# A change to a kernel

A Trainium2 kernel in Tile for eight cores. Each change is traced through the code before it is run; then its result is given, and at the end why.

## The inputs

From the reference program:

~~~python
kernel_name = 'mk_xattn_ffn_d1_seqx_r2_f5041a'
~~~

The reference program's inputs, by name, type and shape, before any split over the cores:

~~~text
x: bfloat16 [64, 512, 512]
ctx_1024: bfloat16 [64, 77, 512]
L0_xattn_Wq: bfloat16 [512, 16, 32]
L0_xattn_Wk: bfloat16 [512, 4, 32]
L0_xattn_Wv: bfloat16 [512, 4, 32]
L0_xattn_Wo: bfloat16 [32, 512]
L0_ffn_weight: bfloat16 [512, 512]
L0_ffn_bias: bfloat16 [512]
~~~

## The kernel

This version passes the check below.

~~~python
import numpy as np
import ml_dtypes
from contextlib import ExitStack
from concourse import mybir, bass
from concourse.libnrt import get_dma_mask_from_physical, PhysicalAddress, logical_to_physical_core_id
F = mybir.ActivationFunctionType
A = mybir.AluOpType
AX = mybir.AxisListType
E = mybir.EngineType
bf = mybir.dt.bfloat16
f16 = mybir.dt.float16
f32 = mybir.dt.float32
NB = 8
NSLOT = 5
NTOK = 77
OFF = 1536.0
CRED = 2
NPIECE = [4, 4, 4, 2, 1]
RD_LO, RD_HI = 1e-18, 1e18
LN127 = float(np.log(127.0))
def input_shard_spec():
    return {
        "x": (("core_a", "core_b", "hbm"), None, None),
        "ctx_1024": (("core_a", "core_b", "hbm"), None, None),
    }
def _tables():
    d = 32
    inv = 1.0 / 10000.0 ** (np.arange(0, d, 2, dtype=np.float32) / d)
    def tab(pos):
        ang = pos[None, :].astype(np.float32) * inv[:, None].astype(np.float32)
        ang = np.repeat(ang, 2, axis=0)
        ang = np.tile(ang, (4, 1))
        return np.cos(ang).astype(np.float32), np.sin(ang).astype(np.float32)
    pos = np.array([4 * p + j for j in range(4) for p in range(128)])
    cq, sq = tab(pos)
    ck, sk = tab(np.arange(NTOK))
    return np.concatenate([cq, sq], 1), np.concatenate([ck, sk], 1)
def kernel(tc, ins, outs):
    nc = tc.nc
    out = outs[0]
    x, ctx = ins["x"], ins["ctx_1024"]
    Wq, Wk, Wv, Wo = (ins["L0_xattn_" + n] for n in ("Wq", "Wk", "Wv", "Wo"))
    Wf, bias_in = ins["L0_ffn_weight"], ins["L0_ffn_bias"]
    V, S_, T, G, SY = nc.vector, nc.scalar, nc.tensor, nc.gpsimd, nc.sync
    tq, tk = _tables()
    d_tq = nc.inline_tensor(tq.astype(ml_dtypes.bfloat16), name="d_tq")
    d_tk = nc.inline_tensor(tk, name="d_tk")
    d_idb = nc.inline_tensor(np.eye(128, dtype=ml_dtypes.bfloat16), name="d_idb")
    d_id = nc.inline_tensor(np.eye(128, dtype=np.float32), name="d_id")
    inv_sqrt = 1.0 / np.sqrt(32.0)
    nc.scalar.preload_act_table_set("natural_log_exp_and_others")
    with ExitStack() as es:
        cp = es.enter_context(tc.sbuf_pool(name="c", bufs=1))
        pp = es.enter_context(tc.psum_pool(name="ps", bufs=1))
        p1s = es.enter_context(ExitStack())
        p1 = p1s.enter_context(tc.sbuf_pool(name="p1", bufs=1))
        wp = p1s.enter_context(tc.sbuf_pool(name="w", bufs=2))
        def aux(shape, dt=f32):
            return pp.tile(shape, dt, tag="fill", name="aux", bufs=1)
        def ps(shape, dt=f32, tag="ps"):
            return pp.tile(shape, dt, tag=tag, name="ps", bufs=2)
        xts = {}
        def load_x(b):
            t = wp.tile([128, 4, 512], bf, name="xin", bufs=4)
            SY.dma_start(out=t[:], in_=x[b].rearrange("(p j) e -> p j e", j=4))
            xts[b] = t
        idb = cp.tile([128, 128], bf, name="idb")
        SY.dma_start(out=idb[:], in_=d_idb[:, :])
        load_x(0)
        ctxs = p1.tile([128, 5, 512], bf, name="ctxs")
        cf = ctx.rearrange("b a e -> (b a) e")
        SY.dma_start(out=ctxs[:, 0:3, :], in_=cf[0:384].rearrange("(t p) e -> p t e", p=128))
        wk = p1.tile([128, 4, 4, 32], bf, name="wk")
        SY.dma_start(out=wk[:], in_=Wk.rearrange("(c p) h d -> p c h d", p=128))
        wq = p1.tile([128, 4, 4, 4, 32], bf, name="wq")
        SY.dma_start(out=wq[:].rearrange("p c k g d -> p c (k g d)"),
                     in_=Wq.rearrange("(c p) h d -> p c (h d)", p=128))
        tabk = p1.tile([128, 2, NTOK], f32, name="tabk")
        SY.dma_start(out=tabk[:].rearrange("p a n -> p (a n)"), in_=d_tk[:, :])
        tabb = p1.tile([128, 2, 512], bf, name="tabb")
        SY.dma_start(out=tabb[:].rearrange("p a n -> p (a n)"), in_=d_tq[:, :])
        load_x(1)
        wv = p1.tile([128, 4, 128], bf, name="wv")
        SY.dma_start(out=wv[:], in_=Wv.rearrange("(c p) h d -> p c (h d)", p=128))
        wo = p1.tile([128, 512], bf, name="wo")
        for h in range(4):
            SY.dma_start(out=wo[32 * h:32 * h + 32, :], in_=Wo[:, :])
        load_x(2)
        SY.dma_start(out=ctxs[:, 3, :], in_=cf[384:512])
        SY.dma_start(out=ctxs[0:104, 4, :], in_=cf[512:616])
        load_x(3)
        idf = cp.tile([128, 128], f32, name="idf")
        SY.dma_start(out=idf[:], in_=d_id[:, :])
        lrow = cp.tile([97, 128], bf, name="lrow")
        rrow = cp.tile([97, 512], bf, name="rrow")
        G.memset(lrow[:], 0.0)
        G.memset(rrow[:], 0.0)
        G.memset(lrow[0:1, :], OFF)
        G.memset(lrow[32:33, :], OFF)
        SY.dma_start(out=rrow[64:65, :], in_=bias_in.rearrange("(o n) -> o n", o=1))
        eps = cp.tile([128, 1], f32, name="eps")
        offt = cp.tile([128, 1], f32, name="offt")
        zero = cp.tile([128, 1], f32, name="zero")
        V.memset(zero[:], 0.0)
        idh = cp.tile([128, 128], f16, name="idh")
        G.tensor_copy(idh[:], idf[:])
        ones = cp.tile([128, 128], f32, name="ones")
        G.memset(ones[:], 1.0)
        v1 = p1.tile([NTOK, NB, 4, 33], bf, name="v1")
        G.memset(v1[:, :, :, 32:33], 1.0)
        wkp = p1.tile([128, 4, 4, 16, 2], bf, name="wkp")
        wkv = wk[:].rearrange("p c h (i t) -> p (c h i) t", t=2)
        wkpv = wkp[:].rearrange("p c h i t -> p (c h i) t")
        wqa = p1.tile([128, 4, 4, 32], f32, name="wqa")
        wqb = p1.tile([128, 4, 4, 32], f32, name="wqb")
        wqs = p1.tile([128, 4, 128], bf, name="wqs")
        xh = [cp.tile([128, 4, 512], bf, name=f"xh{b}") for b in range(NB)]
        mv = cp.tile([128, NB, 4, 2], f32, name="mv")
        lnv = cp.tile([128, NB, 4], f32, name="lnv")
        rstd = cp.tile([128, NB, 4], f32, name="rstd")
        negm = p1.tile([128, NB, 4], f32, name="negm")
        def bn(b, j):
            st = wp.tile([128, 6], f32, name="st", bufs=8)
            V.bn_stats(st[:], xts[b][:, j, :])
            V.bn_aggr(mv[:, b, j, :], st[:])
        def rstd_(b, part=False):
            S_.activation(lnv[:, b, :], mv[:, b, :, 1], F.Ln, bias=eps[:])
            S_.activation(rstd[:, b, :], lnv[:, b, :], F.Exp, scale=-0.5)
            n = 2 if part else 4
            V.tensor_scalar(negm[:, b, 0:n], mv[:, b, 0:n, 0], -1.0, None, A.mult)
        nmrs = cp.tile([128, NB, 4], f32, name="nmrs")
        def nmr_(b):
            V.tensor_tensor(nmrs[:, b, :], negm[:, b, :], rstd[:, b, :], A.mult)
        s12 = cp.tile([128, NB, 2, 4], f32, name="s12")
        def act_mean(b, js):
            for j in js:
                jk = wp.tile([128, 512], bf, name="jk", bufs=2)
                S_.activation(jk[:], xts[b][:, j, :], F.Identity, accum_out=s12[:, b, 0, j:j + 1])
            sl = slice(js[0], js[-1] + 1)
            V.tensor_scalar(mv[:, b, sl, 0], s12[:, b, 0, sl], 1.0 / 512, None, A.mult)
            V.tensor_scalar(negm[:, b, sl], s12[:, b, 0, sl], -1.0 / 512, None, A.mult)
        def act_var(b, js):
            for j in js:
                jk = wp.tile([128, 512], bf, name="jk", bufs=2)
                S_.activation(jk[:], xts[b][:, j, :], F.Square, bias=negm[:, b, j:j + 1], accum_out=s12[:, b, 1, j:j + 1])
            sl = slice(js[0], js[-1] + 1)
            V.tensor_scalar(mv[:, b, sl, 1], s12[:, b, 1, sl], 1.0 / 512, None, A.mult)
        def xhat(b, j, eng):
            if eng is S_:
                S_.activation(xh[b][:, j, :], xts[b][:, j, :], F.Identity, bias=nmrs[:, b, j:j + 1], scale=rstd[:, b, j:j + 1])
                return
            eng.tensor_scalar(xh[b][:, j, :], xts[b][:, j, :], negm[:, b, j:j + 1], rstd[:, b, j:j + 1], A.add, A.mult)
        ctxT = [p1.tile([128, 4, 384], bf, name="ctxT0"), p1.tile([128, 4, 308], bf, name="ctxT1")]
        kc = [p1.tile([128, 308], bf, name=f"kc{i}") for i in range(2)]
        ks = [p1.tile([128, 308], bf, name=f"ks{i}") for i in range(2)]
        ck = tabk[:, 0:1, :].broadcast_to([128, 4, NTOK])
        sk = tabk[:, 1:2, :].broadcast_to([128, 4, NTOK])
        wkpf = wkp[:].rearrange("p c h i t -> p c (h i t)")
        wkf = wk[:].rearrange("p c h d -> p c (h d)")
        def ctx_T(hf, cs_):
            for c in cs_:
                if hf == 0:
                    pt = ps([128, 384], bf)
                    for t in range(3):
                        T.transpose(pt[:, 128 * t:128 * t + 128], ctxs[:, t, 128 * c:128 * c + 128], idb[:])
                    S_.copy(ctxT[0][:, c, :], pt[:])
                else:
                    pt = aux([128, 2, 128], bf)
                    T.transpose(pt[:, 0, :], ctxs[:, 3, 128 * c:128 * c + 128], idb[:])
                    T.transpose(pt[:, 1, 0:104], ctxs[0:104, 4, 128 * c:128 * c + 128], idb[0:104, 0:104])
                    G.tensor_copy(ctxT[1][:, c, 0:76], ctxT[0][:, c, 308:384])
                    V.tensor_copy(ctxT[1][:, c, 76:308], pt[:].rearrange("p u t -> p (u t)")[:, 0:232])
        kts = {}
        def kproj_mm(hf, u):
            if u == 0:
                t1 = wp.tile([128, 4, 4, NTOK], bf, name="kt", bufs=1)
                kts[hf] = t1
            w_ = (wkf, wkpf)[u]
            kp = aux([128, 4, NTOK])
            for c in range(4):
                T.matmul(kp[:].rearrange("p b a -> p (b a)"), w_[:, c, :], ctxT[hf][:, c, 0:308], start=c == 0, stop=c == 3)
            kts[hf, u] = kp
        def kproj_rope(hf, u):
            kp, t1 = kts[hf, u], kts[hf]
            if hf == 1:
                kb = wp.tile([128, 4, NTOK], bf, name="kb", bufs=2)
                S_.copy(kb[:], kp[:])
                G.tensor_tensor(t1[:, 2 * u], kb[:], ck, A.mult)
                G.tensor_tensor(t1[:, 2 * u + 1], kb[:], sk, A.mult)
                if u == 1:
                    G.tensor_tensor(kc[hf][:].rearrange("p (b a) -> p b a", b=4), t1[:, 0], t1[:, 3], A.add)
                    G.tensor_tensor(ks[hf][:].rearrange("p (b a) -> p b a", b=4), t1[:, 1], t1[:, 2], A.subtract)
                return
            V.tensor_tensor(t1[:, 2 * u], kp[:], ck, A.mult)
            V.tensor_tensor(t1[:, 2 * u + 1], kp[:], sk, A.mult)
            if u == 1:
                V.tensor_tensor(kc[hf][:].rearrange("p (b a) -> p b a", b=4), t1[:, 0], t1[:, 3], A.add)
                V.tensor_tensor(ks[hf][:].rearrange("p (b a) -> p b a", b=4), t1[:, 1], t1[:, 2], A.subtract)
        def vproj(hf):
            vp = aux([NTOK, 4, 128])
            for bb in range(4):
                for c in range(4):
                    T.matmul(vp[:, bb, :], ctxT[hf][:, c, NTOK * bb:NTOK * bb + NTOK], wv[:, c, :], start=c == 0, stop=c == 3)
            S_.copy(v1[:, 4 * hf:4 * hf + 4, :, 0:32], vp[:].rearrange("p b (h d) -> p b h d", h=4))
        wbar4 = cp.tile([128, 1], bf, name="wbar4")
        woc = cp.tile([128, 512], bf, name="woc")
        def out_proj():
            wosum = p1.tile([128, 1], f32, name="wosum")
            wbar = p1.tile([128, 1], f32, name="wbar")
            S_.activation(woc[:], wo[:], F.Identity, accum_out=wosum[:])
            V.tensor_scalar(wbar[:], wosum[:], -0.25 / 512, None, A.mult)
            V.tensor_scalar(wbar4[:], wosum[:], 0.25 / 512, None, A.mult)
            S_.activation(woc[:], wo[:], F.Identity, bias=wbar[:], scale=0.25)
        oT = [cp.tile([128, 512], bf, name=f"oT{b}") for b in range(NB)]
        ymax = cp.tile([128, NB * 4], f32, name="ymax")
        ssq = cp.tile([128, NB * 4], f32, name="ssq")
        mu = cp.tile([128, NB, 4], f32, name="mu")
        def ymm(b, j):
            yp = pp.tile([128, 512], f32, tag="y", name="yp", bufs=2)
            T.matmul(yp[:], idb[:], xh[b][:, j, :], start=True, stop=False)
            T.matmul(yp[:], oT[b][:, 128 * j:128 * j + 128], woc[:], start=False, stop=True)
            return yp
        st_ = {}
        def filler(src, n):
            fill = aux([128, 256])
            with tc.high_priority(offset=-100000):
                for _ in range(n):
                    T.matmul(fill[:], idb[:], src, start=True, stop=True)
        def x_T(b, jj):
            if jj == 0:
                xT = wp.tile([128, 4, 4, 128], bf, name="xT", bufs=3)
                st_["xT", b] = xT
            pt = ps([128, 2, 4, 128], bf)
            for u in range(2):
                for c in range(4):
                    T.transpose(pt[:, u, c, :], xh[b][:, 2 * jj + u, 128 * c:128 * c + 128], idb[:])
            st_["xTp", b, jj] = pt
        def x_ev(b, jj, eng):
            pt, xT = st_["xTp", b, jj], st_["xT", b]
            dst = xT[:, :, 2 * jj:2 * jj + 2, :].rearrange("p c u t -> p u c t")
            if eng is S_:
                S_.copy(dst, pt[:])
            else:
                V.tensor_copy(dst, pt[:])
        def q_mm(b):
            xT = st_["xT", b]
            qp = ps([128, 512])
            for c in range(4):
                T.matmul(qp[:], wqs[:, c, :], xT[:, c].rearrange("p j t -> p (j t)"), start=c == 0, stop=c == 3)
            st_["qp", b] = qp
        def q_ev(b):
            qb = wp.tile([128, 512], bf, name="qb")
            S_.copy(qb[:], st_["qp", b][:])
            st_["qb", b] = qb
        def rope(b, eng):
            src = st_["qb", b] if ("qb", b) in st_ else st_["qp", b]
            qc = wp.tile([128, 512], bf, name="qc", bufs=3)
            qs = wp.tile([128, 512], bf, name="qs", bufs=3)
            eng.tensor_tensor(qc[:], src[:], tabb[:, 0, :], A.mult)
            eng.tensor_tensor(qs[:], src[:], tabb[:, 1, :], A.mult)
            st_["q", b] = (qc, qs)
        def score(b, hh):
            if hh == 0:
                P = wp.tile([NTOK, 4, 512], bf, name="P", bufs=3)
                st_["P", b] = P
            P = st_["P", b]
            qc, qs = st_["q", b]
            ksl = slice(NTOK * (b % 4), NTOK * (b % 4) + NTOK)
            sps = {}
            for h in hh, hh + 1:
                sp = sps[h] = pp.tile([NTOK, 512], f32, tag="s", name="sp", bufs=2)
                T.matmul(sp[:], kc[b // 4][32 * h:32 * h + 32, ksl], qc[32 * h:32 * h + 32, :], start=True, stop=False)
            for h in hh, hh + 1:
                T.matmul(sps[h][:], ks[b // 4][32 * h:32 * h + 32, ksl], qs[32 * h:32 * h + 32, :], start=False, stop=True)
            st_["sps", b, hh] = sps
        def expo(b, h):
            S_.activation(st_["P", b][:, h, :], st_["sps", b, h // 2 * 2][h][:], F.Exp, scale=inv_sqrt)
        def attv(b, k):
            P = st_["P", b]
            if k == 0:
                ot = wp.tile([128, 4, 128], bf, name="ot")
                st_["ot", b] = ot
            ot = st_["ot", b]
            av = pp.tile([128, 8, 33], f32, tag="av", name="av", bufs=1)
            for j in range(2):
                for h in range(4):
                    T.matmul(av[:, 4 * j + h, :], P[:, h, 256 * k + 128 * j:256 * k + 128 * j + 128], v1[:, b, h, :], start=True, stop=True)
            st_["av", b, k] = av
        rdall = p1.tile([128, NB, 4, 4], f32, name="rdall")
        def norm(b, k):
            for _ in norm_steps(b, k):
                pass
        def o_T(b):
            op = ps([128, 512], bf)
            for j in range(4):
                T.transpose(op[:, 128 * j:128 * j + 128], st_["ot", b][:, j, :], idb[:])
            st_["op", b] = op
        def oT_ev(b):
            V.tensor_copy(oT[b][:], st_["op", b][:])
        def ystat(b, j):
            if j == 0:
                y2 = wp.tile([128, 4, 512], bf, name="y2", bufs=3)
                st_["y2", b] = y2
            st_["yp", b, j] = ymm(b, j)
        def ysq(b, j):
            S_.activation(st_["y2", b][:, j, :], st_["yp", b, j][:], F.Square, accum_out=ssq[:, 4 * b + j:4 * b + j + 1])
        def ytree(b, part=2):
            y2 = st_["y2", b]
            for n in (256, 128, 64, 32)[:1] if part == 0 else (128, 64, 32) if part == 1 else (256, 128, 64, 32):
                V.tensor_tensor(y2[:, :, 0:n], y2[:, :, 0:n], y2[:, :, n:2 * n], A.max)
            if part > 0:
                V.tensor_reduce(ymax[:, 4 * b:4 * b + 4], y2[:, :, 0:32], AX.X, A.max)
        def norm_steps(b, k):
            av, ot = st_["av", b, k], st_["ot", b]
            rd = rdall[:, b, 2 * k:2 * k + 2, :]
            V.reciprocal(rd.rearrange("p u h -> p (u h)"), av[:, :, 32])
            yield
            rd2 = wp.tile([128, 2, 4], f32, name="rd2")
            V.tensor_tensor(rd2[:], rd, rstd[:, b, 2 * k:2 * k + 2].unsqueeze(2).broadcast_to([128, 2, 4]), A.mult)
            yield
            V.tensor_tensor(ot[:, 2 * k:2 * k + 2, :].rearrange("p u (h d) -> p (u h) d", h=4), av[:, :, 0:32],
                            rd2[:].rearrange("p u h -> p (u h)").unsqueeze(2).broadcast_to([128, 8, 32]), A.mult)
            yield
        def omean(b):
            mp = aux([128, 4])
            for j in range(4):
                T.matmul(mp[:, j:j + 1], oT[b][:, 128 * j:128 * j + 128], wbar4[:], start=True, stop=True)
            S_.copy(mu[:, b, :], mp[:])
        chk = p1.tile([128, NB, 16], f32, name="chk")
        ok = p1.tile([128, 2], f32, name="ok")
        def guard(b0, b1, k):
            r = rdall[:, b0:b1].rearrange("p b u h -> p b (u h)")
            V.tensor_scalar(chk[:, b0:b1], r, RD_LO, None, A.is_ge)
            V.scalar_tensor_tensor(chk[:, b0:b1], r, RD_HI, chk[:, b0:b1], A.is_le, A.mult)
            V.tensor_reduce(ok[:, k:k + 1], chk[:, b0:b1], AX.XY, A.min)
        def guard_flag():
            ok1 = p1.tile([128, 1], f32, name="ok1")
            V.tensor_tensor(ok1[:], ok[:, 0:1], ok[:, 1:2], A.mult)
            fp_ = aux([1, 128])
            T.transpose(fp_[:], ok1[:], idf[:])
            flag = p1.tile([1, 1], mybir.dt.int32, name="flag")
            V.tensor_reduce(flag[:], fp_[:], AX.X, A.min)
            return flag
        def exact(b):
            for k in 0, 1:
                x_T(b, k)
                x_ev(b, k, V)
            q_mm(b)
            q_ev(b)
            rope(b, V)
            qc, qs = st_["q", b]
            P = wp.tile([NTOK, 4, 512], bf, name="P", bufs=3)
            st_["P", b] = P
            ksl = slice(NTOK * (b % 4), NTOK * (b % 4) + NTOK)
            for j in range(4):
                jt = slice(128 * j, 128 * j + 128)
                sp = pp.tile([128, 4, NTOK], f32, tag="s", name="se", bufs=2)
                for h in range(4):
                    hs_ = slice(32 * h, 32 * h + 32)
                    T.matmul(sp[:, h, :], qc[hs_, jt], kc[b // 4][hs_, ksl], start=True, stop=False)
                    T.matmul(sp[:, h, :], qs[hs_, jt], ks[b // 4][hs_, ksl], start=False, stop=True)
                rm = wp.tile([128, 4], f32, name="rm")
                V.tensor_reduce(rm[:], sp[:], AX.X, A.max)
                df = wp.tile([128, 4, NTOK], f32, name="df", bufs=1)
                V.tensor_tensor(df[:], sp[:], rm[:].unsqueeze(2).broadcast_to([128, 4, NTOK]), A.subtract)
                pe = wp.tile([128, 4, NTOK], bf, name="pe", bufs=1)
                S_.activation(pe[:], df[:], F.Exp, scale=inv_sqrt)
                pt = ps([NTOK, 4, 128], bf)
                for h in range(4):
                    T.transpose(pt[:, h, :], pe[:, h, :], idb[:])
                V.tensor_copy(P[:, :, jt], pt[:])
            for k in 0, 1:
                attv(b, k)
                norm(b, k)
            o_T(b)
            oT_ev(b)
            for j in range(4):
                ystat(b, j)
                ysq(b, j)
            ytree(b)
            omean(b)
        wt = cp.tile([128, 4, 512], bf, name="wt")
        ws = cp.tile([128, 1], f32, name="ws")
        rws = cp.tile([128, 1], f32, name="rws")
        wff = {}
        def ffn_a():
            wab = p1.tile([128, 512], bf, name="wab")
            acc = p1.tile([128, 4], f32, name="acc")
            wff["acc"] = acc
            for k in range(4):
                S_.activation(wab[:], st_["wf"][:, k, :], F.Abs, accum_out=acc[:, k:k + 1])
        def ffn_b():
            acc1 = p1.tile([128, 1], f32, name="acc1")
            V.tensor_reduce(acc1[:], wff["acc"][:], AX.X, A.add)
            sp = aux([128, 1])
            T.matmul(sp[:], ones[:], acc1[:], start=True, stop=True)
            V.tensor_scalar(ws[:], sp[:], 1.0 / 262144, None, A.mult)
            V.reciprocal(rws[:], ws[:])
            thr = p1.tile([128, 2], f32, name="thr")
            V.tensor_scalar(thr[:, 0:1], ws[:], 0.5, None, A.mult)
            V.tensor_scalar(thr[:, 1:2], ws[:], -0.5, None, A.mult)
            wff["thr"] = thr
            wff["ta"] = p1.tile([128, 4, 512], bf, name="ta")
            wff["tb"] = p1.tile([128, 4, 512], bf, name="tb")
        def ffn_c(k):
            ta, tb, thr = wff["ta"], wff["tb"], wff["thr"]
            V.tensor_scalar(ta[:, k, :], st_["wf"][:, k, :], thr[:, 0:1], None, A.is_gt)
            V.tensor_scalar(tb[:, k, :], st_["wf"][:, k, :], thr[:, 1:2], None, A.is_lt)
            V.tensor_tensor(ta[:, k, :], ta[:, k, :], tb[:, k, :], A.subtract)
        def ffn_d(kc_):
            pt = aux([128, 512], bf)
            for oc in range(4):
                T.transpose(pt[:, 128 * oc:128 * oc + 128], wff["ta"][:, oc, 128 * kc_:128 * kc_ + 128], idb[:])
            V.tensor_copy(wt[:, kc_, :], pt[:])
        def ffn_e():
            onesb = p1.tile([128, 1], bf, name="onesb")
            G.memset(onesb[:], 1.0)
            sp2 = aux([1, 512])
            for kc_ in range(4):
                T.matmul(sp2[:], onesb[:], wt[:, kc_, :], start=kc_ == 0, stop=kc_ == 3)
            csum = p1.tile([1, 512], f32, name="csum")
            V.tensor_scalar(csum[:], sp2[:], -1.0, None, A.mult)
            V.tensor_copy(rrow[0:1, :], csum[:])
            lo = p1.tile([1, 512], bf, name="lo")
            V.tensor_tensor(lo[:], csum[:], rrow[0:1, :], A.subtract)
            V.tensor_copy(rrow[32:33, :], lo[:])
        zt = p1.tile([128, 256], bf, name="zt")
        V.memset(zt[:], 0.0)
        ms = es.enter_context(ExitStack())
        ms.enter_context(tc.manual_schedule(engines={E.PE, E.Activation, E.DVE, E.Pool}))
        def filler(n):
            fill = aux([128, 256])
            for _ in range(n):
                T.matmul(fill[:], zt[:, 0:128], zt[:], start=True, stop=True)
        V.memset(eps[:], 1e-5)
        V.memset(offt[:], OFF)
        G.tensor_scalar(wkpv[:, :, 0:1], wkv[:, :, 1:2], -1.0, 0.0, A.mult, A.add)
        G.tensor_copy(wkpv[:, :, 1:2], wkv[:, :, 0:1])
        G.tensor_tensor(wqa[:], wq[:, :, :, 0, :], wq[:, :, :, 1, :], A.add)
        def yfill(n, src=None):
            fl = pp.tile([128, 256], f32, tag="y", name="fl", bufs=2)
            with tc.high_priority(offset=-150):
                for _ in range(n):
                    T.matmul(fl[:], zt[:, 0:128], zt[:] if src is None else src, start=True, stop=True)
        def reload(b):
            if b + 4 < NB:
                load_x(b + 4)
            elif b + 4 == NB:
                wf = wp.tile([128, 4, 512], bf, tag="xin", name="wf", bufs=4)
                SY.dma_start(out=wf[:], in_=Wf.rearrange("(c p) k -> p c k", p=128))
                st_["wf"] = wf
        def run(*fs):
            for f in fs:
                if f is not None:
                    f()
        def nsteps(b, k):
            g_ = norm_steps(b, k) if 0 <= b < NB else None
            return [(lambda: next(g_)) if g_ is not None else None] * 3
        G.tensor_tensor(wqb[:], wq[:, :, :, 2, :], wq[:, :, :, 3, :], A.add)
        filler(14)
        for j in range(4):
            bn(0, j)
        ctx_T(0, [0, 1])
        rstd_(0)
        nmr_(0)
        ctx_T(0, [2, 3])
        xhat(0, 0, V)
        xhat(0, 1, V)
        xhat(0, 2, S_)
        xhat(0, 3, S_)
        reload(0)
        kproj_mm(0, 0)
        x_T(0, 0)
        x_ev(0, 0, S_)
        kproj_rope(0, 0)
        bn(1, 0)
        x_T(0, 1)
        x_ev(0, 1, V)
        V.tensor_tensor(wqs[:].rearrange("p c (h d) -> p c h d", h=4), wqa[:], wqb[:], A.add)
        kproj_mm(0, 1)
        act_mean(1, [2, 3])
        q_mm(0)
        kproj_rope(0, 1)
        act_var(1, [2, 3])
        q_ev(0)
        rope(0, V)
        vproj(0)
        ms.close()
        yfill(8)
        bn(1, 1)
        rstd_(1, True)
        nmr_(1)
        for j in range(4):
            xhat(1, j, (G, G, S_, S_)[j])
        reload(1)
        for i in range(NB):
            hs, hv, hy, ht = i < NB, 0 <= i - 1 < NB, 0 <= i - 2 < NB, i - 3 >= 0
            hx, hb = i + 2 < NB, i + 3 < NB
            if i > 0 and i + 1 < NB:
                q_ev(i + 1)
            if hs:
                score(i, 0)
            if ht:
                ytree(i - 3, 0)
            if hs:
                expo(i, 0)
                expo(i, 1)
            if i == 0:
                for k in 0, 1:
                    x_T(1, k)
                    x_ev(1, k, (S_, V)[k])
                q_mm(1)
                q_ev(1)
                rope(1, V)
                out_proj()
                for j in range(4):
                    bn(2, j)
                rstd_(2)
                nmr_(2)
            if i + 2 < NB:
                for j in range(4):
                    xhat(i + 2, j, S_ if i == 0 and j >= 2 else G)
                reload(i + 2)
            if i > 0 and i + 1 < NB:
                rope(i + 1, G)
            n0, n1 = nsteps(i - 1, 0), nsteps(i - 1, 1)
            if hv:
                attv(i - 1, 0)
            run(n0[0])
            if hb:
                bn(i + 3, 0)
            run(n0[1])
            if hb:
                bn(i + 3, 1)
            run(n0[2])
            if ht:
                ytree(i - 3, 1)
            if hy:
                ystat(i - 2, 0)
                ysq(i - 2, 0)
            if hs:
                score(i, 2)
                expo(i, 2)
                expo(i, 3)
            if hy:
                ystat(i - 2, 1)
                ysq(i - 2, 1)
            if hx:
                x_T(i + 2, 0)
                x_ev(i + 2, 0, S_)
            if hv:
                attv(i - 1, 1)
            run(n1[0])
            if hb:
                bn(i + 3, 2)
            run(n1[1])
            if hb:
                bn(i + 3, 3)
                rstd_(i + 3)
            run(n1[2])
            if hy:
                ystat(i - 2, 2)
                ysq(i - 2, 2)
            if hx:
                x_T(i + 2, 1)
                x_ev(i + 2, 1, V)
            if hy:
                ystat(i - 2, 3)
                ysq(i - 2, 3)
            if hv:
                o_T(i - 1)
                oT_ev(i - 1)
            if hx:
                q_mm(i + 2)
            if hv:
                omean(i - 1)
            if i < 2:
                yfill(14)
            if i == 0:
                ctx_T(1, [0, 1, 2, 3])
            if i == 1:
                kproj_mm(1, 0)
                kproj_rope(1, 0)
            if i == 2:
                kproj_mm(1, 1)
                kproj_rope(1, 1)
                vproj(1)
            if i == 5:
                ffn_a()
                ffn_b()
            if i == 6:
                for k in range(4):
                    ffn_c(k)
        L = NB - 1
        attv(L, 0)
        norm(L, 0)
        ystat(L - 1, 0)
        ysq(L - 1, 0)
        guard(0, L, 0)
        attv(L, 1)
        norm(L, 1)
        guard(L, NB, 1)
        flag = guard_flag()
        ytree(L - 2)
        ystat(L - 1, 1)
        ysq(L - 1, 1)
        o_T(L)
        oT_ev(L)
        for j in 2, 3:
            ystat(L - 1, j)
            ysq(L - 1, j)
        for j in range(4):
            ystat(L, j)
            ysq(L, j)
            V.tensor_reduce(ymax[:, 4 * L + j:4 * L + j + 1], st_["yp", L, j][:], AX.X, A.max, apply_absolute_value=True)
        V.tensor_tensor(ymax[:, 4 * L:], ymax[:, 4 * L:], ymax[:, 4 * L:], A.mult)
        ytree(L - 1)
        omean(L)
        for k in range(4):
            ffn_d(k)
        ffn_e()
        safe = nc.values_load(flag[0:1, 0:1], min_val=0, max_val=1)
        with tc.If(safe == 0):
            for b in range(NB):
                exact(b)
        every = cp.tile([1, 8, 1], f32, name="every")
        var2 = cp.tile([128, 32], f32, name="var2")
        std = cp.tile([128, NB, 4], f32, name="std")
        stdf = std[:].rearrange("p b j -> p (b j)")
        rstdf = rstd[:].rearrange("p b j -> p (b j)")
        S_.activation(std[:], lnv[:], F.Exp, scale=0.5)
        rs2 = cp.tile([128, 32], f32, name="rs2")
        V.tensor_tensor(rs2[:], rstdf, rstdf, A.mult)
        V.tensor_scalar(rs2[:], rs2[:], 1e-5, None, A.mult)
        mu1 = cp.tile([128, 32], f32, name="mu1")
        V.tensor_tensor(mu1[:], mu[:].rearrange("p b j -> p (b j)"), stdf, A.mult)
        V.tensor_tensor(mu1[:], mu1[:], mv[:, :, :, 0].rearrange("p b j -> p (b j)"), A.add)
        V.scalar_tensor_tensor(var2[:], ssq[:], 1.0 / 512, rs2[:], A.mult, A.add)
        rv2 = cp.tile([128, 32], f32, name="rv2")
        V.reciprocal(rv2[:], var2[:])
        am = cp.tile([128, 32], f32, name="am")
        V.tensor_tensor(am[:], ymax[:], rv2[:], A.mult)
        am1 = cp.tile([128, 1], f32, name="am1")
        V.tensor_reduce(am1[:], am[:], AX.X, A.max)
        tp = ps([1, 128])
        T.transpose(tp[:], am1[:], idf[:])
        mine = cp.tile([1, 1], f32, name="mine")
        V.tensor_reduce(mine[:], tp[:], AX.X, A.max)
        def p2r(t):
            b, j = t // 4, t % 4
            yp = ymm(b, j)
            r = cp.tile([128, 512], bf, name="r", bufs=4)
            S_.activation(r[:], yp[:], F.Identity, bias=mu1[:, t:t + 1], scale=stdf[:, t:t + 1])
            st_["p2", t] = [yp, r]
        def p2q(t):
            q16 = cp.tile([128, 512], f16, name="q16", bufs=3)
            S_.activation(q16[:], st_["p2", t][0][:], F.Identity, bias=offt[:], scale=g[:, t:t + 1])
            st_["p2", t][0] = q16
        m_all = cp.tile([1, 1], f32, name="m_all")
        lnv2 = cp.tile([128, 32], f32, name="lnv2")
        S_.activation(lnv2[:], var2[:], F.Ln)
        for t in range(2):
            p2r(t)
        p1s.close()
        p2 = es.enter_context(tc.sbuf_pool(name="p2", bufs=1, reuse_waits="tile"))
        land = [[p2.tile([128, 7, 2048 // n], bf, name=f"land{s}_{j}") for j in range(n)] for s, n in enumerate(NPIECE)]
        with tc.collective(replica_groups=[list(range(8))], shared_outs=[every[:]], sems=1) as cc:
            cc.remote_dma_broadcast_einops(every[:], mine[:], remote_sem=cc.sems[0], repeat="R p f -> S p R f")
            cc.wait_inc(cc.sems[0], 16, acquire=[every[:]])
        with tc.collective(replica_groups=[list(range(8))], shared_outs=[l[:] for s in land for l in s],
                           sems=sum(NPIECE) + 2 * (NB - NSLOT)) as cc:
            V.tensor_reduce(m_all[:], every[:].rearrange("p r f -> p (r f)"), AX.X, A.max)
            mb = ps([128, 1])
            T.matmul(mb[:], ones[0:1, :], m_all[:], start=True, stop=True)
            lnm = cp.tile([128, 1], f32, name="lnm")
            S_.activation(lnm[:], mb[:], F.Ln)
            hb = cp.tile([128, 1], f32, name="hb")
            V.tensor_scalar(hb[:], lnm[:], -0.5, LN127, A.mult, A.add)
            g = cp.tile([128, 32], f32, name="g")
            S_.activation(g[:], lnv2[:], F.Exp, bias=hb[:], scale=-0.5)
            isc = cp.tile([128, 2], f32, name="isc")
            S_.activation(isc[:, 0:1], hb[:], F.Exp, scale=-1.0)
            S_.activation(isc[:, 1:2], hb[:], F.Exp)
            cs = cp.tile([128, 1], f32, name="cs")
            V.tensor_tensor(cs[:], isc[:, 0:1], ws[:], A.mult)
            V.scalar_tensor_tensor(lrow[64:65, :], ones[64:65, :], isc[64:65, 1:2], rws[64:65, 0:1].broadcast_to([1, 128]), A.mult, A.mult)
            def p2b(t):
                q16, r = st_["p2", t]
                qp = ps([128, 4, 128], f16)
                for c in range(4):
                    T.transpose(qp[:, c, :], q16[:, 128 * c:128 * c + 128], idh[:])
                qT = cp.tile([128, 4, 128], f16, name="qT", bufs=3)
                V.tensor_scalar(qT[:], qp[:], OFF + 127, OFF - 128, A.min, A.max)
                st_["qT", t] = qT
            def p2c(t):
                b, j = t // 4, t % 4
                qT = st_["qT", t]
                fp = pp.tile([128, 512], f32, tag="s", name="fp", bufs=2)
                for c in range(4):
                    T.matmul(fp[:], qT[:, c, :], wt[:, c, :], start=c == 0, stop=False)
                T.matmul(fp[:], lrow[:], rrow[:], start=False, stop=True)
                V.scalar_tensor_tensor(stg[b][:, j, :], fp[:], cs[:], st_["p2", t][1][:], A.mult, A.add)
            stg = xh
            NT = 4 * NB
            for t in range(NT + 2):
                if 2 <= t < NT:
                    p2r(t)
                if t < NT:
                    p2q(t)
                if 0 <= t - 1 < NT:
                    p2b(t - 1)
                if 0 <= t - 2 < NT:
                    p2c(t - 2)
            ov = out.rearrange("b (p j) e -> b p (j e)", j=4)
            oj = out.rearrange("(r b) (p j) e -> p r b j e", b=NB, j=4)
            sems = list(cc.sems)
            arr = [[sems.pop(0) for _ in range(n)] for n in NPIECE] + [[sems.pop(0)] for _ in range(NB - NSLOT)]
            credit = sems
            with tc.manual_schedule(engines={E.Pool, E.SP}):
                for arm in tc.SwitchCoreId([E.Pool, E.SP], n=256):
                    rank = arm.logical % 8
                    base = arm.logical - rank
                    root = logical_to_physical_core_id(base, int(arm) // 128, trn_type="TRN2")
                    if rank != 0:
                        pa = PhysicalAddress.from_phys(root)
                        mask = get_dma_mask_from_physical(arm.pa.phys, root)
                        for b in range(NB):
                            if b >= NSLOT:
                                cc.wait_inc(credit[b - NSLOT], CRED, block_collective=True)
                            pieces = land[b % NSLOT]
                            w = 2048 // len(pieces)
                            for k, ld in enumerate(pieces):
                                src = stg[b][:].rearrange("p j e -> p (j e)")[:, k * w:k * w + w]
                                cc.remote_dma(ld[:, rank - 1, :], src, remote_sem=arr[b][k if b < NSLOT else 0],
                                              pid=pa.pnc, routing_id=pa.rid, dma_engine_mask=mask)
                    else:
                        tot = 0
                        for r_ in range(1, 8):
                            ph = logical_to_physical_core_id(base + r_, int(arm) // 128, trn_type="TRN2")
                            tot += bin(get_dma_mask_from_physical(ph, root)).count("1")
                        cc.wait_entry_barrier(synchronizes=[])
                        for b in range(NB):
                            pieces = land[b % NSLOT]
                            n = len(pieces)
                            w = 4 // n
                            if b >= NSLOT:
                                SY.dma_start(out=ov[b], in_=stg[b][:].rearrange("p j e -> p (j e)"))
                                cc.wait_inc(arr[b][0], tot * n, acquire=[l[:] for l in pieces])
                            for k in range(n):
                                if b < NSLOT:
                                    SY.dma_start(out=ov[b][:, k * w * 512:(k + 1) * w * 512],
                                                 in_=stg[b][:, k * w:(k + 1) * w, :].rearrange("p j e -> p (j e)"))
                                    cc.wait_inc(arr[b][k], tot, acquire=[pieces[k][:]])
                                if n == 4:
                                    SY.dma_start(out=oj[:, 1:8, b, k, :], in_=pieces[k][:])
                                else:
                                    for r_ in range(1, 8):
                                        SY.dma_start(out=ov[8 * r_ + b][:, k * w * 512:(k + 1) * w * 512], in_=pieces[k][:, r_ - 1, :])
                            if b + NSLOT < NB:
                                up = cc.remote_sem_update_broadcast(credit[b], release=[l[:] for l in pieces])
                                assert up is None or up.ins.remote_sem_inc() == 8 * CRED
                        for k in range(NB - NSLOT):
                            cc.wait_inc(credit[k], CRED, block_collective=True)
~~~

## The check

Each version is built for the chip and then run in the instruction-level simulator with its race detector on. The run must end, and the outputs must be finite and agree with the reference within bounds. A version can fail by a data race, a semaphore race, a deadlock, NaN or inf, wrong values, a read of memory that it has not written, or a refusal by the build. The simulator fills memory that was never written with NaN and refuses most reads of bytes that still belong to an earlier tile. Tile gives a tile its slot at its first write; tiles of one tag take their slots in the order in which the code first writes them, while other ready work may be reordered; a deadlock over slots is found when the kernel is built.

## Change 1, to the kernel above

~~~diff
--- before.py
+++ after.py
@@ -620,7 +620,7 @@
             ffn_d(k)
         ffn_e()
         safe = nc.values_load(flag[0:1, 0:1], min_val=0, max_val=1)
-        with tc.If(safe == 0):
+        with tc.If(safe == 1):
             for b in range(NB):
                 exact(b)
         every = cp.tile([1, 8, 1], f32, name="every")
~~~

### Trace

1. The diff has one hunk. `with tc.If(safe == 0):` becomes `with tc.If(safe == 1):`. It alters when `exact(b)` runs for b = 0..7. Written inside: `xT`, `qb`, `qc`, `qs`, `P`, `rm`, `df`, `pe`, `ot`, `oT[b]`, `y2`, `ymax`, `ssq`, `mu`, `rdall`, `rd2`, and PSUM tags `ps`, `s`, `av`, `y`, `fill`. Nothing is added to the program text, and tags and shapes stand.

2. Which value does `safe` have? `guard` writes `chk` as 1.0 where `rdall` lies in [1e-18, 1e18]. `ok` is the minimum, `guard_flag` multiplies the two halves, transposes, and takes the minimum into an int32. `rdall` is the reciprocal of a sum of 77 exponentials, so for ordinary scores it is near 0.01. Thus `safe` is 1 and the block, formerly skipped, now runs whole.

3. Are the inputs of `exact` still valid? `xh[b]` is overwritten only later through `stg = xh`. `tabb`, `kc`, `ks`, `v1`, `wqs` and `rdall` belong to p1, closed by `p1s.close()` after the block. `woc`, `wbar4`, `rstd` are in cp. All were written in the main loop, so no unwritten read appears here.

4. Is the arithmetic equal? `sp[:, h, :]` is `qc[hs_, jt]` ([32,128]) transposed times `kc[...]` ([32,77]), plus the `qs`/`ks` part: [128 tokens, 77]. The row maximum is subtracted, `Exp` gives `pe`, and the transposes give `P[:, :, jt]` as [77,4,128]. `attv` reads columns 256k+128j, the layout that `score` and `expo` produce. Subtracting the maximum cancels in `norm`. Finite and equivalent, up to rounding.

5. Are the statistics rewritten consistently? `ysq` gives squares and `ssq`; `ytree(b)` gives the maximum square in `ymax[:, 4b:4b+4]`; for b = 7 the main path squares an absolute maximum, the same quantity. `omean` rewrites `mu`. `am`, `var2` and `mu1` are computed after the block. Consistent.

6. Space and operands: `df` is 4·77·4 = 1232 bytes, `pe` 616, `rm` 16; these tiles were allocated in the version that builds. `sp` is also 1232 bytes, inside one 2 KiB bank. `V.tensor_tensor(df[:], sp[:], rm...)` has one PSUM input. Legal.

7. Accumulation in `sp`: for each h the `start=True` matmul is followed at once by its `start=False` partner, and head h+1 starts after head h is issued complete. Clearing the bank's bits then costs nothing, since the earlier data stays. The bits raise no fault.

8. Does anything else separate the heads? `hs_ = slice(32 * h, 32 * h + 32)` puts h = 0,1,2,3 on row groups at partitions 0, 32, 64, 96. All write 128 partitions of the one `sp` bank: columns 0..76, 77..153, 154..230, 231..307. The Trainium skill's TensorE page states that matmuls on distinct row groups run concurrently. Its PSUM page states that different row tiles may not access the same bank at the same time, that software must synchronise them, and that four or more columns raise the collision error.

9. Trip h = 0 to 1: the `qs`/`ks` matmul of head 0 on rows 0..31 is followed by the `qc`/`kc` matmul of head 1 on rows 32..63, into the same bank and all four quadrants. No evacuation or other engine's instruction lies between them. Tile gives two TensorE instructions queue order only, which does not cover different row tiles. The middle trip (1 to 2) and the last (2 to 3) repeat it, for each j and b.

10. Does the ordinary path share this? `score` allocates a separate `sp` tile per head, `sps[h] = pp.tile(...)`, with two buffers, so concurrent row tiles have different banks. The next pair reuses a slot only after `expo` has read it. The conflict is particular to `exact`, which `safe == 0` kept from running.

11. Other places: `av` holds K = 77 matmuls from start partition 0, one row position. In the block the transposes into `pt` read all 128 partitions. The collective code sees the same `mine`, `every` and semaphores. Nothing further is found.

12. Weighing: values should be right and the build unchanged, but the newly executed block lets different row tiles write one bank with nothing ordering them. The forecast is a PSUM conflict in the first `exact` trip; the remaining doubt is whether the simulator treats in-order matmuls as ordered.

Verdict before the run: it fails with a data race (chance of passing: 42 in 100).

### Result

The version failed with a data race.

~~~text
concourse.bass_interp.WorkerRaceCondition: Worker process crashed during simulation: 1 (exit code 1), 2 (exit code 1), 3 (exit code 1), 4 (exit code 1), 5 (exit code 1), 6 (exit code 1), 7 (exit code 1), 8 (exit code 1)
Worker 1 raised bass_rust.PsumBankConflict: PSUM bank conflict (core 0): PE WRITE(se_1560) and the earlier PE WRITE(se_1560) both use PSUM bank 5, partitions 0-31, and nothing orders them: the earlier instruction is PE instruction #1288 and engine PE is only synchronized with PE instructions through #1282. PSUM collision: two Tensor Engine matmuls from different row tiles (stationary operands at SBUF partitions 0 and 32, tiling mode 32x128) write the same PSUM bank quadrant (partitions 0-127 and 0-127) without ordering. The PE array runs different row tiles of one tiling mode concurrently; on  [cut]
Prior Instruction I-1562 :  PE Matmult out=[dt.float32@se_1560_set:[[308, 128], [1, 77]]] in=[dt.bfloat16@ks0_177_set:[[308, 32], [1, 77]], dt.bfloat16@qs_1556_set:[[512, 32], [1, 128]]] start_tensor_calc=False stop_tensor_calc=True tile_size=(32, 128) tile_position=(0, 0) ldweights=False  layer=timed_kernel
Current Instruction I-1563 :  PE Matmult out=[dt.float32@se_1560_set+77:[[308, 128], [1, 77]]] in=[dt.bfloat16@kc0_175_set+9856:[[308, 32], [1, 77]], dt.bfloat16@qc_1555_set+16384:[[512, 32], [1, 128]]] start_tensor_calc=True stop_tensor_calc=False tile_size=(32, 128) tile_position=(32, 0) ldweights=False  layer=timed_kernel
Prior Instruction Traceback:
File "kernel.py", line 625, in kernel
exact(b)
File "kernel.py", line 361, in exact
T.matmul(sp[:, h, :], qs[hs_, jt], ks[b // 4][hs_, ksl], start=False, stop=True)
~~~

## Trying a fix

Step 9 found it. I-1562 (`qs`/`ks`, tile (0, 0)) and I-1563 (`qc`/`kc`, tile (32, 0)) are heads 0 and 1 in bank 5 of `se_1560`. `safe == 1` exposes them. Each head needs its own tile, evacuated before reuse, as `score` and `expo` arrange.

~~~diff
--- before.py
+++ after.py
@@ -355,13 +355,13 @@
             for j in range(4):
                 jt = slice(128 * j, 128 * j + 128)
-                sp = pp.tile([128, 4, NTOK], f32, tag="s", name="se", bufs=2)
+                rm = wp.tile([128, 4], f32, name="rm")
+                df = wp.tile([128, 4, NTOK], f32, name="df", bufs=1)
                 for h in range(4):
                     hs_ = slice(32 * h, 32 * h + 32)
-                    T.matmul(sp[:, h, :], qc[hs_, jt], kc[b // 4][hs_, ksl], start=True, stop=False)
-                    T.matmul(sp[:, h, :], qs[hs_, jt], ks[b // 4][hs_, ksl], start=False, stop=True)
-                rm = wp.tile([128, 4], f32, name="rm")
-                V.tensor_reduce(rm[:], sp[:], AX.X, A.max)
-                df = wp.tile([128, 4, NTOK], f32, name="df", bufs=1)
-                V.tensor_tensor(df[:], sp[:], rm[:].unsqueeze(2).broadcast_to([128, 4, NTOK]), A.subtract)
+                    sp = pp.tile([128, NTOK], f32, tag="s", name="se", bufs=2)
+                    T.matmul(sp[:], qc[hs_, jt], kc[b // 4][hs_, ksl], start=True, stop=False)
+                    T.matmul(sp[:], qs[hs_, jt], ks[b // 4][hs_, ksl], start=False, stop=True)
+                    V.tensor_reduce(rm[:, h:h + 1], sp[:], AX.X, A.max)
+                    V.tensor_tensor(df[:, h, :], sp[:], rm[:, h:h + 1].broadcast_to([128, NTOK]), A.subtract)
                 pe = wp.tile([128, 4, NTOK], bf, name="pe", bufs=1)
                 S_.activation(pe[:], df[:], F.Exp, scale=inv_sqrt)
~~~

Heads 0 and 1 get different banks. Head 2 takes the slot of head 0 only after the Vector reduction and subtraction have read it, so every change of row tile within a bank is ordered. Tag `s` keeps two buffers and a smaller tile, and `rm` and `df` keep their sizes. The block never ran to its end, so a later fault in `exact` or a rounding difference could still show; its printed layout gives no sign of either. Chance of passing: 84 in 100.

The patched version passed the check.

The run confirms that one `sp` tile per head clears the conflict while `safe == 1` stays and the block runs; the version was not run on a chip. The patch cures the fault. It gives up the four heads sharing one tile with a single reduction and subtraction: there are now four of each per `j`, and heads 2 and 3 wait for the Vector reads of heads 0 and 1. The code shows no other place to mend.

## Why change 1 failed

The rule that decides is on the Trainium skill's PSUM page: different row tiles may not write one bank × quadrant at the same time, and software must order them. Before the change `safe == 0` was false for these inputs, so the block was skipped. A chip would be harmed too: that page records error 1004 for such writes at four or more fp32 columns, and these have 77. The chip case itself is not run.

The trace in hindsight. The forecast was right. Steps 8 and 9 decided it, and step 10 rightly separates `score`, with its tile per head.

Step 3 is false in "All were written in the main loop": `rstd_(0)`, `rstd_(1, True)`, `vproj(0)` and `kproj_rope(0, 1)` precede `for i in range(NB)`, so part of `rstd`, `v1`, `kc` and `ks` was written earlier, and so were all of `tabb` (a load) and `wqs`. The last batch of `rdall` is written after the loop, by `norm(L, 0)` and `norm(L, 1)`. The conclusion that no unwritten read appears is unaffected.

Step 12's doubt, whether the simulator counts in-order matmuls as ordered, is settled: it does not across row tiles. The patched version keeps `safe == 1` and passed, so steps 4 and 5 on values are borne out, within the bounds of the check, for the form with a tile per head.

To carry over. When a change makes a formerly skipped branch run, check its PSUM writes as new code: matmuls of one tiling mode from different row tiles (operands that start at different partitions among 0, 32, 64 and 96) that write one bank × quadrant need an ordering between them beyond TensorE queue order. Separate banks avoid the conflict.
